# A change to a kernel

A Trainium2 kernel in raw Bass. Each change is traced through the code before it is run; then its result is given, and at the end why.

## The inputs

From the reference program:

~~~python
kernel_name = 'mk_prb_d1_jaxref_r8_82943a'
_drawn_inputs = setup_inputs
def setup_inputs(seed: int=0):
    np.random.seed(seed)
    _w = jnp.asarray
    def _L0_attn_setup():
        import jax, jax.numpy as jnp
        import numpy as np
        EPS_RMS = 1.1920929e-07
        def rms_norm(x):
            ms = jnp.mean(jnp.square(x), axis=-1, keepdims=True)
            return x * jax.lax.rsqrt(ms + EPS_RMS)
        def parallel_prefix_matmul(M):
            B, T = (M.shape[0], M.shape[1])
            T_pad = 1 << (T - 1).bit_length()
            if T_pad != T:
                eye = jnp.broadcast_to(jnp.eye(2, dtype=M.dtype), (B, T_pad - T, M.shape[2], 2, 2))
                M = jnp.concatenate([M, eye], axis=1)
            S = M
            stride = 1
            while stride < T_pad:
                prod = jnp.matmul(S[:, stride:], S[:, :T_pad - stride])
                S = jnp.concatenate([S[:, :stride], prod], axis=1)
                stride *= 2
            return S[:, :T]
        key = jax.random.key(seed)
        k1, k2, k3, k4 = jax.random.split(key, 4)
        B, T, D, k = (4, 256, 128, 32)
        x = jax.random.normal(k1, (B, T, D), dtype=jnp.float32)
        W_m = jax.random.normal(k2, (k * 4, D), dtype=jnp.float32) / np.sqrt(D)
        v_vec = jax.random.normal(k3, (k, 2, 1), dtype=jnp.float32) * 0.02
        W_proj = jax.random.normal(k4, (D, k * 2), dtype=jnp.float32) / np.sqrt(k * 2)
        out_scale = jnp.ones((D,), dtype=jnp.float32)
        return {'x': x, 'W_m': W_m, 'v_vec': v_vec, 'W_proj': W_proj, 'out_scale': out_scale}
    _L0_attn_in = _L0_attn_setup()
    def _L0_ffn_setup():
        import jax, jax.numpy as jnp
        import numpy as np
        N_EMBD = 128
        N_STATE = 512
        key = jax.random.key(seed)
        k_x, k_w1, k_b1, k_w2, k_b2 = jax.random.split(key, 5)
        x = jax.random.normal(k_x, (4, 256, N_EMBD), dtype=jnp.float32)
        w1 = jax.random.normal(k_w1, (N_EMBD, N_STATE), dtype=jnp.float32) * (1.0 / np.sqrt(N_EMBD))
        b1 = jax.random.normal(k_b1, (N_STATE,), dtype=jnp.float32) * 0.02
        w2 = jax.random.normal(k_w2, (N_STATE, N_EMBD), dtype=jnp.float32) * (1.0 / np.sqrt(N_STATE))
        b2 = jax.random.normal(k_b2, (N_EMBD,), dtype=jnp.float32) * 0.02
        return {'x': x, 'w1': w1, 'b1': b1, 'w2': w2, 'b2': b2}
    _L0_ffn_in = _L0_ffn_setup()
    _d = {'L0_attn_x': _L0_attn_in['x'], 'L0_attn_W_m': _L0_attn_in['W_m'], 'L0_attn_v_vec': _L0_attn_in['v_vec'], 'L0_attn_W_proj': _L0_attn_in['W_proj'], 'L0_attn_out_scale': _L0_attn_in['out_scale'], 'L0_ffn_w1': _L0_ffn_in['w1'], 'L0_ffn_b1': _L0_ffn_in['b1'], 'L0_ffn_w2': _L0_ffn_in['w2'], 'L0_ffn_b2': _L0_ffn_in['b2']}
    _x0 = _d['L0_attn_x']
    _d['L0_attn_x'] = jax.random.normal(jax.random.fold_in(jax.random.key(seed), 1), (16, 256, 128), dtype=_x0.dtype)
    del _x0
    return _d
def setup_inputs(seed=0):
    import zlib
    import numpy as np
    out = dict(_drawn_inputs(seed))
    spreads = {'L0_attn_out_scale': (1.0, 0.6)}
    factors = {'L0_attn_W_m': 8.0,
     'L0_attn_v_vec': 8.0,
     'L0_attn_W_proj': 8.0,
     'L0_ffn_b1': 8.0,
     'L0_ffn_b2': 5.83}
    for name, (base, spread) in spreads.items():
        noise = np.random.default_rng([zlib.crc32(name.encode()), seed]).standard_normal(out[name].shape)
        drawn = base * np.exp(spread * noise) if base else spread * noise
        out[name] = jnp.asarray(drawn.astype(out[name].dtype))
    for name, factor in factors.items():
        out[name] = (out[name] * factor).astype(out[name].dtype)
    return out
~~~

## The kernel

This version passes the check below. Lines that stand in the diff are not repeated here, as marked.

~~~python
# ... lines 1 to 3 stand in the diff
F32 = mybir.dt.float32
F32R = mybir.dt.float32r
ALU = mybir.AluOpType
ACT = mybir.ActivationFunctionType
LN_EPS = 1e-5
RMS_EPS = 1.1920929e-07
NORM_FLOOR = 1e-6
RSQRT_MAGIC = float(0x5F1FFFF9)
RSQRT_A, RSQRT_B = 0.703952253, 0.703952253 * 2.38924456
RSQRT_C = 1.5 + 3e-7
WARM_UP = 12
def block_kernel(nc, x, W_m, v_vec, W_proj, out_scale, w1, b1, w2, b2, out):
    B, T, D = x.shape
    K = v_vec.shape[0]
    NH = w1.shape[1]
    P = 128
    G = P // K
    NB = B // G
    NT = T // P
    NJ = NB * NT
    HC = NH // P
    IJ = 4
    CH = G * P
    L = 8
    S = T // L
    CT = P // L
    assert (P, G, NJ, D, NT) == (128, 4, 8, 128, 2) and K * G == P and S == 32
    x_v = x.rearrange("(g b) (h p) d -> b h p g d", g=G, p=P)
    out_v = out.rearrange("(g b) (h p) d -> b h p g d", g=G, p=P)
    ctx = ExitStack()
    with ctx:
        def sb(name, shape, dt=F32):
            return ctx.enter_context(nc.sbuf_tensor(name, shape, dt))
        def sem(name):
            return ctx.enter_context(nc.semaphore(name))
        ident = sb("ident", [P, P])
        wmT = sb("wmT", [P, IJ * K])
        w1_sb = sb("w1_sb", [P, NH])
        w1_hi = sb("w1_hi", [P, NH], F32R)
        w1_lo = sb("w1_lo", [P, NH], F32R)
# ... lines 44 to 52 stand in the diff
        stats = sb("stats", [P, NJ, G, 6])
        mv = sb("mv", [P, NJ, G, 2])
        sd = sb("sd", [P, NJ, G])
        rstd = sb("rstd", [P, NJ, G])
        nmr = sb("nmr", [P, NJ, G])
        ms_a = sb("ms_a", [P, NJ, G])
        ms_b = sb("ms_b", [P, NJ, G])
        floor = sb("floor", [P, NJ, G])
        xT = sb("xT", [P, 4, CH])
        xT_hi = sb("xT_hi", [P, 4, CH], F32R)
        xT_lo = sb("xT_lo", [P, 4, CH], F32R)
        sq = sb("sq", [P, 2, G, IJ, K])
# ... lines 65 to 70 stand in the diff
        rb = sb("rb", [P, 2 * G, K])
        winv = sb("winv", [P, 2, G, K])
        Mn = sb("Mn", [P, 2, IJ, G, K])
        MT = sb("MT", [P, NB, L, IJ, S])
        ST = sb("ST", [P, NB, L, 2, 2, S])
        PR = sb("PR", [P, 2, 2, 2, 2, 2, S])
        CP = sb("CP", [P, 2, 2, 2, 2, S // 2])
        SEG2 = sb("SEG2", [P, 2, 2, 2, S // 2])
        SEG4 = sb("SEG4", [P, 2, 2, 2, S // 4])
        SEG8 = sb("SEG8", [P, 2, 2, 2, S // 8])
# ... lines 81 to 86 stand in the diff
        x_loaded = [sem(f"x_loaded{j}") for j in range(NJ)]
        wm_loaded, w1_loaded, w2_loaded = sem("wm_loaded"), sem("w1_loaded"), sem("w2_loaded")
        b_loaded, wp_loaded, v_loaded = sem("b_loaded"), sem("wp_loaded"), sem("v_loaded")
        out_stored = sem("out_stored")
# ... lines 91 to 97 stand in the diff
        m_done, sq_ready = sem("m_done"), sem("sq_ready")
        nsq_step, nsq_ready, rsqrt_step = sem("nsq_step"), sem("nsq_ready"), sem("rsqrt_step")
        winv_ready, mn_ready = sem("winv_ready"), sem("mn_ready")
        mt_done, mt_ready = sem("mt_done"), sem("mt_ready")
        prod_ready, state_ready = sem("prod_ready"), sem("state_ready")
        seg_step, h_ready = sem("seg_step"), sem("h_ready")
        f1_done, gelu_ready = sem("f1_done"), sem("gelu_ready")
# ... lines 105 to 117 stand in the diff
                sp.dma_start(x_sb[:, j], x_v[j // NT, j % NT]).then_inc(x_loaded[j], 16)
                if j == 1:
                    sp.dma_start(wmT[:, :], W_m).then_inc(wm_loaded, 16)
                    sp.dma_start(w1_sb[:, :], w1).then_inc(w1_loaded, 16)
                if j == 3:
                    sp.dma_start(b1_sb[:, :], b1).then_inc(b_loaded, 16)
            sp.dma_start(b2_sb[:, :], b2.rearrange("(a d) -> a d", a=1).broadcast_to([P, D])).then_inc(b_loaded, 16)
            sp.dma_start(w2_sb[:, :, :], w2.rearrange("(c p) e -> p c e", p=P)).then_inc(w2_loaded, 16)
# ... lines 126 to 136 stand in the diff
            nc.gpsimd.memset(ident[:, :], 0.0).then_inc(zeroed, 1)
            pool.wait_ge(zeroed, 1)
# ... lines 139 to 173 stand in the diff
                act.wait_ge(mv_ready, p + 1)
                js = slice(2 * p, 2 * p + 2)
                nc.scalar.activation(sd[:, js], mv[:, js, :, 1], ACT.Sqrt, bias=LN_EPS).then_inc(sd_ready, 1)
            def take_xT(j):
# ... lines 178 to 183 stand in the diff
                nc.scalar.copy(xT_hi[:, j % 4], ps[T_BANK[j % 2]][:, :]).then_inc(hi_ready, 1)
            def squares(j):
                act.wait_ge(m_done, j + 1)
                if j >= 2:
# ... lines 188 to 194 stand in the diff
                last.then_inc(xn_ready, 1)
            def take_MT(j):
                lane = (j % NT) * CT
                act.wait_ge(mt_done, j + 1)
                src = ps[M_BANK[j % 2]][:, :].rearrange("p (a c l) -> p a l c", a=IJ, l=L)
                dst = MT[:, j // NT, :, :, lane:lane + CT].rearrange("p l a c -> p a l c")
                nc.scalar.copy(dst, src).then_inc(mt_ready, 1)
            def gelus(j, blocks=range(HC)):
                for c in blocks:
                    act.wait_ge(f1_done, HC * j + c + 1)
                    nc.scalar.activation(g_sb[:, c, j], ps[F_BANK[c % 2]][:, :], ACT.Gelu,
                                         bias=b1_sb[:, c:c + 1]).then_inc(gelu_ready, 1)
            std_dev(0)
            normalise_x(1)
# ... lines 209 to 245 stand in the diff
            def matrices(j):
                pe.wait_ge(xT_ready, j + 1)
                if j == 0:
                    pe.wait_ge(wm_loaded, 16)
                if j >= 2:
                    pe.wait_ge(mt_ready, j - 1)
                for g in range(G):
                    mm = nc.tensor.matmul(ps[M_BANK[j % 2]][:, g * P:(g + 1) * P], xT[:, j % 4, g * P:(g + 1) * P],
                                          wmT[:, :], start=True, stop=True)
                mm.then_inc(m_done, 1)
            def transpose_M(j):
                pe.wait_ge(mn_ready, j + 1)
                for a in range(IJ):
                    mm = nc.tensor.transpose(ps[M_BANK[j % 2]][:, a * P:(a + 1) * P], Mn[:, j % 2, a], ident[:, :])
                mm.then_inc(mt_done, 1)
            def ffn_in(j, blocks=range(HC)):
                if j == 0:
                    pe.wait_ge(w1_ready, 1)
                pe.wait_ge(hi_ready, j + 1)
                for c in blocks:
                    if HC * j + c >= 2:
                        pe.wait_ge(gelu_ready, HC * j + c - 1)
                    bank, cols = ps[F_BANK[c % 2]], slice(c * P, (c + 1) * P)
                    nc.tensor.matmul(bank[:, :], w1_hi[:, cols], xT_hi[:, j % 4], start=True, stop=False)
                    nc.tensor.matmul(bank[:, :], w1_lo[:, cols], xT_hi[:, j % 4], start=False, stop=False)
                    if c == 0:
                        pe.wait_ge(lo_ready, j + 1)
                    nc.tensor.matmul(bank[:, :], w1_hi[:, cols], xT_lo[:, j % 4], start=False,
                                     stop=True).then_inc(f1_done, 1)
            def ffn_out(j):
                bank = ps[O_BANK[j]]
                if j == 0:
                    pe.wait_ge(w2_loaded, 16)
                pe.wait_ge(gelu_ready, HC * (j + 1))
# ... lines 280 to 286 stand in the diff
                for g in range(G):
                    for c in range(HC):
# ... lines 289 to 301 stand in the diff
                nc.tensor.matmul(ps[F_BANK[0]][:, 0:P], ident[:, :], ident[:, :], start=True, stop=True)
            transpose_x(0)
# ... lines 304 to 351 stand in the diff
                nc.vector.reciprocal(rstd[:, js], sd[:, js]).then_inc(rstd_ready, 1)
                dve.wait_ge(rstd_ready, p + 1)
                nc.vector.scalar_tensor_tensor(nmr[:, js], mv[:, js, :, 0], -1.0, rstd[:, js],
                                               ALU.mult, ALU.mult).then_inc(nmr_ready, 1)
            def normalise_x(j):
# ... lines 357 to 369 stand in the diff
                nc.vector.tensor_tensor(sq2[:, :, :, :], s4[:, :, 0:2], s4[:, :, 2:4], ALU.add).then_inc(nsq_step, 1)
                tick()
                dve.wait_ge(nsq_step, 2 * p + 1)
# ... lines 373 to 405 stand in the diff
                    if j >= 2:
                        dve.wait_ge(mt_done, j - 1)
                    src = ps[M_BANK[j % 2]][:, :].rearrange("p (g a k) -> p a g k", g=G, a=IJ)
# ... lines 409 to 418 stand in the diff
                    done = counted("seg", seg_step, nc.vector.tensor_tensor(
                        tmp[:, k, :, :, 0:n], later[:, k].unsqueeze(1).broadcast_to([P, 2, 2, n]),
                        earlier[:, :, k].unsqueeze(2).broadcast_to([P, 2, 2, n]), ALU.mult))
                    yield
                dve.wait_ge(seg_step, done)
                done = counted("seg", seg_step, nc.vector.tensor_tensor(dst, tmp[:, 0, :, :, 0:n],
                                                                        tmp[:, 1, :, :, 0:n], ALU.add))
                yield
                dve.wait_ge(seg_step, done)
            def carry(dst, tmp, mat, vec):
                n = dst.shape[-1]
                done = counted("seg", seg_step, nc.vector.tensor_tensor(
                    tmp[:, :, :, 0:n], mat, vec.unsqueeze(2).broadcast_to([P, 2, 2, n]), ALU.mult))
                yield
                dve.wait_ge(seg_step, done)
                done = counted("seg", seg_step, nc.vector.tensor_tensor(dst, tmp[:, 0, :, 0:n], tmp[:, 1, :, 0:n],
                                                                        ALU.add))
                yield
                dve.wait_ge(seg_step, done)
            def scan(b):
                dve.wait_ge(mt_ready, NT * (b + 1))
                state = counted("state", state_ready, nc.vector.tensor_copy(
                    ST[:, b, 0], MT[:, b, 0].rearrange("p (i c) s -> p c i s", i=2)))
                yield
                for l in range(1, L):
                    pr = PR[:, b % 2, l % 2]
                    m = MT[:, b, l].rearrange("p (i k) s -> p i (k s)", i=2)
                    st = ST[:, b, l - 1].rearrange("p c k s -> p c (k s)")
                    dve.wait_ge(state_ready, state)
                    prod = counted("prod", prod_ready, nc.vector.tensor_tensor(
                        pr.rearrange("p i c k s -> p i c (k s)"), m.unsqueeze(2).broadcast_to([P, 2, 2, 2 * S]),
                        st.unsqueeze(1).broadcast_to([P, 2, 2, 2 * S]), ALU.mult))
                    yield
                    dve.wait_ge(prod_ready, prod)
                    state = counted("state", state_ready, nc.vector.tensor_tensor(
                        ST[:, b, l].rearrange("p c i s -> p i c s"), pr[:, :, :, 0], pr[:, :, :, 1], ALU.add))
                    yield
                tot, hs = ST[:, b, L - 1], HS[:, b]
                s2, s4, s8, cp, hp = SEG2[:, b % 2], SEG4[:, b % 2], SEG8[:, b % 2], CP[:, b % 2], HP[:, b % 2]
                dve.wait_ge(state_ready, state)
                yield from compose(s2, cp, tot[:, :, :, 1::2], tot[:, :, :, 0::2])
                yield from compose(s4, cp, s2[:, :, :, 1::2], s2[:, :, :, 0::2])
                yield from compose(s8, cp, s4[:, :, :, 1::2], s4[:, :, :, 0::2])
                if b == 0:
                    dve.wait_ge(hs_ready, 1)
                for q in range(S // 8 - 1):
                    yield from carry(hs[:, :, 8 * q + 8:8 * q + 9], hp, s8[:, :, :, q:q + 1],
                                     hs[:, :, 8 * q:8 * q + 1])
                yield from carry(hs[:, :, 4::8], hp, s4[:, :, :, 0::2], hs[:, :, 0::8])
                yield from carry(hs[:, :, 2::4], hp, s2[:, :, :, 0::2], hs[:, :, 0::4])
                yield from carry(hs[:, :, 1::2], hp, tot[:, :, :, 0::2], hs[:, :, 0::2])
                lp = MT[:, b].rearrange("p l a s -> p (l a s)").rearrange("p (c l r s) -> p c l r s", c=2, l=L, r=2)
                for c in range(2):
                    done = counted("seg", seg_step, nc.vector.tensor_tensor(
                        lp[:, c], ST[:, b, :, c],
                        hs[:, c].unsqueeze(1).unsqueeze(1).broadcast_to([P, L, 2, S]), ALU.mult))
                    yield
                dve.wait_ge(seg_step, done)
                nc.vector.tensor_tensor(h[:, b].rearrange("p i (c l) -> p l i c", l=L), lp[:, 0], lp[:, 1],
                                        ALU.add).then_inc(h_ready, 1)
                yield
            def output(j):
                dve.wait_ge(y_done, j + 1)
# ... lines 482 to 535 stand in the diff
_OUTS = [((16, 256, 128), 'float32')]
def kernel(**inputs):
    import numpy as _np
    import concourse.bacc as _bacc
    from concourse import mybir as _mybir
    from concourse.bass_utils import run_bass_kernel_spmd as _run
    nc = _bacc.Bacc("TRN2", target_bir_lowering=False, num_devices=1)
    laid = dict(inputs)
    laid['L0_attn_W_m'] = _np.asarray(inputs['L0_attn_W_m']).reshape(32, 4, 128).transpose(2, 1, 0).reshape(128, 128)
    laid['L0_attn_W_proj'] = _np.asarray(inputs['L0_attn_W_proj']).reshape(128, 32, 2).transpose(1, 2, 0)
    laid['L0_ffn_b1'] = _np.asarray(inputs['L0_ffn_b1']).reshape(4, 128).T
    arrays, args = {}, []
    for name in _INS:
        a = _np.ascontiguousarray(laid[name])
        arrays[f"in_{name}_dram"] = a
        args.append(nc.dram_tensor(f"in_{name}_dram", a.shape, _mybir.dt.from_np(a.dtype), kind="ExternalInput").ap())
    for i, (shape, dtype) in enumerate(_OUTS):
        dt = _mybir.dt.from_np(_np.dtype(dtype))
        args.append(nc.dram_tensor(f"out_{i}_dram", shape, dt, kind="ExternalOutput").ap())
    block_kernel(nc, *args)
    r = _run(nc, [arrays], core_ids=[0])
    got = tuple(r.results[0][f"out_{i}_dram"] for i in range(len(_OUTS)))
    return got[0]
~~~

## The check

Each version is built for the chip and then run in the instruction-level simulator with its race detector on. The run must end, and the outputs must be finite and agree with the reference within bounds. A version can fail by a data race, a semaphore race, a deadlock, NaN or inf, wrong values, a read of memory that it has not written, or a refusal by the build. The simulator fills memory that was never written with NaN and refuses most reads of bytes that still belong to an earlier tile.

## Change 1, to the kernel above

~~~diff
--- before.py
+++ after.py
@@ -1,3 +1,4 @@
+import itertools
 from contextlib import ExitStack
 import concourse.bass as bass
 from concourse import mybir
@@ -44,9 +45,9 @@
         w2_sb = sb("w2_sb", [P, HC, D])
         b1_sb = sb("b1_sb", [P, HC])
         b2_sb = sb("b2_sb", [P, D])
-        wp_rep = sb("wp_rep", [P, 2, D])
+        wp_rep = sb("wp_rep", [P, D])
         osc_sb = sb("osc_sb", [P, D])
-        wp_bd = sb("wp_bd", [P, 2, G * D])
+        wp_bd = sb("wp_bd", [P, 2, D])
         v_sb = sb("v_sb", [P, 2])
         x_sb = sb("x_sb", [P, NJ, G, D])
         xn = sb("xn", [P, NJ, G, D])
@@ -65,6 +66,8 @@
         sq2 = sb("sq2", [P, 2 * G, 2, K])
         nsq0 = sb("nsq0", [P, 2 * G, K])
         nsq = sb("nsq", [P, 2 * G, K])
+        vv = sb("vv", [P, 2, 4 * G])
+        lv = sb("lv", [P, 4, 4 * G])
         ry = sb("ry", [P, 2 * G, K])
         ry1 = sb("ry1", [P, 2 * G, K])
         ra = sb("ra", [P, 2 * G, K])
@@ -81,6 +84,7 @@
         HP = sb("HP", [P, 2, 2, 2, S // 2])
         HS = sb("HS", [P, NB, 2, S])
         h = sb("h", [P, NB, 2, T])
+        hr = sb("hr", [P, NB, 2, T])
         g_sb = sb("g_sb", [P, HC, NJ, CH])
         ps = [ctx.enter_context(nc.psum_tensor(f"bank{i}", [P, CH], F32)) for i in range(8)]
         T_BANK, M_BANK, F_BANK, O_BANK = (0, 1), (2, 3), (4, 5), (6, 7, 6, 7, 0, 1, 2, 3)
@@ -91,7 +95,7 @@
         zeroed, ident_ready = sem("zeroed"), sem("ident_ready")
         bn_done, mv_ready, sd_ready = sem("bn_done"), sem("mv_ready"), sem("sd_ready")
         rstd_ready, nmr_ready, xn_ready = sem("rstd_ready"), sem("nmr_ready"), sem("xn_ready")
-        xn0_ready = sem("xn0_ready")
+        xn_dve_ready = sem("xn_dve_ready")
         ms_step, floor_ready, resid_ready = sem("ms_step"), sem("floor_ready"), sem("resid_ready")
         resid_half = sem("resid_half")
         xT_done, xT_ready, hi_ready, lo_ready = sem("xT_done"), sem("xT_ready"), sem("hi_ready"), sem("lo_ready")
@@ -105,13 +109,15 @@
         y_done, y_ready = sem("y_done"), sem("y_ready")
         w1hi_ready, w1_ready = sem("w1hi_ready"), sem("w1_ready")
         bd_zeroed, bd_ready = sem("bd_zeroed"), sem("bd_ready")
-        hs_ready = sem("hs_ready")
+        hs_ready, hr_ready = sem("hs_ready"), [sem(f"hr_ready{b}") for b in range(NB)]
+        var_ready = sem("var_ready")
+        DVE_XN, ACT_XN = (0, 2, 3), (1, 4, 5, 6, 7)
         block = ctx.enter_context(nc.Block())
         def wait_xn(eng, j):
-            if j == 0:
-                eng.wait_ge(xn0_ready, 1)
+            if j in DVE_XN:
+                eng.wait_ge(xn_dve_ready, DVE_XN.index(j) + 1)
             else:
-                eng.wait_ge(xn_ready, j)
+                eng.wait_ge(xn_ready, ACT_XN.index(j) + 1)
         @block.sync
         def _(sp):
             for j in range(NJ):
@@ -126,11 +132,28 @@
             sp.dma_start(osc_sb[:, :], out_scale.rearrange("(a d) -> a d", a=1).broadcast_to([P, D])
                          ).then_inc(wp_loaded, 16)
             for g in range(G):
-                sp.dma_start(wp_rep[g * K:(g + 1) * K, :, :], W_proj).then_inc(wp_loaded, 16)
+                i, q = g // 2, g % 2
+                sp.dma_start(wp_rep[g * K:(g + 1) * K, :], W_proj[:, i]).then_inc(wp_loaded, 16)
                 sp.dma_start(v_sb[g * K:(g + 1) * K, :], v_vec.rearrange("k i a -> k (i a)")).then_inc(v_loaded, 16)
-            for j in range(NJ):
+            def remap_h(b):
+                sp.wait_ge(h_ready, b + 1)
+                for g2 in range(2):
+                    for i in range(2):
+                        sp.dma_start(hr[64 * i:64 * i + 64, b, g2], h[64 * g2:64 * g2 + 64, b, i]
+                                     ).then_inc(hr_ready[b], 16)
+            def store(j):
                 sp.wait_ge(y_ready, j + 1)
                 sp.dma_start(out_v[j // NT, j % NT], x_sb[:, j]).then_inc(out_stored, 16)
+            remap_h(0)
+            remap_h(1)
+            store(0)
+            store(1)
+            remap_h(2)
+            store(2)
+            store(3)
+            remap_h(3)
+            for j in range(4, NJ):
+                store(j)
             sp.wait_ge(out_stored, 16 * NJ)
         @block.gpsimd
         def _(pool):
@@ -139,35 +162,67 @@
             nc.gpsimd.affine_select(out=ident[:, :], in_=ident[:, :], compare_op=ALU.not_equal, fill=1.0, base=0,
                                     pattern=[[-1, P]], channel_multiplier=1).then_inc(ident_ready, 1)
             nc.gpsimd.memset(wp_bd[:, :, :], 0.0).then_inc(bd_zeroed, 1)
-            for p in range(NB):
-                js = slice(2 * p, 2 * p + 2)
+            def floors(p, n, step):
+                js = slice(2 * p, 2 * (p + n))
                 pool.wait_ge(rstd_ready, p + 1)
                 nc.gpsimd.tensor_tensor(ms_a[:, js], mv[:, js, :, 1], rstd[:, js], ALU.mult).then_inc(ms_step, 1)
-                pool.wait_ge(ms_step, 2 * p + 1)
+                pool.wait_ge(ms_step, 2 * step + 1)
                 nc.gpsimd.tensor_tensor(ms_b[:, js], ms_a[:, js], rstd[:, js], ALU.mult).then_inc(ms_step, 1)
-                pool.wait_ge(ms_step, 2 * p + 2)
+                pool.wait_ge(ms_step, 2 * step + 2)
                 nc.gpsimd.tensor_scalar(floor[:, js], ms_b[:, js], NORM_FLOOR * NORM_FLOOR,
                                         RMS_EPS * NORM_FLOOR * NORM_FLOOR, ALU.mult, ALU.add).then_inc(floor_ready, 1)
-                for j in (2 * p, 2 * p + 1):
-                    wait_xn(pool, j)
-                    nc.gpsimd.tensor_tensor(x_sb[:, j], x_sb[:, j], xn[:, j], ALU.add).then_inc(resid_half, 1)
-            pool.wait_ge(bd_zeroed, 1)
-            pool.wait_ge(wp_loaded, 16 * (1 + G))
-            for g in range(G):
-                rows = slice(g * K, (g + 1) * K)
-                if g == 0:
-                    pool.wait_ge(resid_half, NJ)
-                else:
-                    pool.wait_ge(bd_ready, g)
-                nc.gpsimd.tensor_tensor(wp_bd[rows, :, g * D:(g + 1) * D], wp_rep[rows, :, :],
-                                        osc_sb[rows, :].unsqueeze(1).broadcast_to([K, 2, D]),
-                                        ALU.mult).then_inc(bd_ready, 1)
-            pool.wait_ge(bd_ready, G)
-            pool.wait_ge(b_loaded, 32)
-            for j in range(NJ):
+            def low_part(j):
+                pool.wait_ge(xT_ready, j + 1)
+                pool.wait_ge(hi_ready, j + 1)
+                if j >= 4:
+                    pool.wait_ge(f1_done, HC * (j - 3))
+                nc.gpsimd.tensor_tensor(xT_lo[:, j % 4], xT[:, j % 4], xT_hi[:, j % 4].bitcast(F32),
+                                        ALU.subtract).then_inc(lo_ready, 1)
+            def residual(j):
+                wait_xn(pool, j)
+                nc.gpsimd.tensor_tensor(x_sb[:, j], x_sb[:, j], xn[:, j], ALU.add).then_inc(resid_half, 1)
+            def add_b2(j):
                 pool.wait_ge(resid_half, j + 1)
                 nc.gpsimd.tensor_tensor(x_sb[:, j], x_sb[:, j], b2_sb[:, :].unsqueeze(1).broadcast_to([P, G, D]),
                                         ALU.add).then_inc(resid_ready, 1)
+            pool.wait_ge(w1_loaded, 16)
+            nc.gpsimd.tensor_copy(w1_hi[:, :], w1_sb[:, :]).then_inc(w1hi_ready, 1)
+            pool.wait_ge(w1hi_ready, 1)
+            nc.gpsimd.tensor_tensor(w1_lo[:, :], w1_sb[:, :], w1_hi[:, :].bitcast(F32),
+                                    ALU.subtract).then_inc(w1_ready, 1)
+            floors(0, 1, 0)
+            low_part(0)
+            low_part(1)
+            floors(1, 1, 1)
+            low_part(2)
+            low_part(3)
+            residual(0)
+            residual(1)
+            floors(2, 2, 2)
+            pool.wait_ge(bd_zeroed, 1)
+            pool.wait_ge(wp_loaded, 16 * (1 + G))
+            for r in range(G):
+                rows = slice(r * K, (r + 1) * K)
+                if r == 0:
+                    pool.wait_ge(resid_half, 2)
+                else:
+                    pool.wait_ge(bd_ready, r)
+                nc.gpsimd.tensor_tensor(wp_bd[rows, r % 2], wp_rep[rows, :], osc_sb[rows, :],
+                                        ALU.mult).then_inc(bd_ready, 1)
+            pool.wait_ge(bd_ready, G)
+            low_part(4)
+            low_part(5)
+            pool.wait_ge(b_loaded, 32)
+            for j in range(2):
+                add_b2(j)
+            residual(2)
+            residual(3)
+            low_part(6)
+            low_part(7)
+            for j in range(4, NJ):
+                residual(j)
+            for j in range(2, NJ):
+                add_b2(j)
         @block.scalar
         def _(act):
             def std_dev(p):
@@ -178,6 +233,7 @@
                 act.wait_ge(xT_done, j + 1)
                 if j >= 4:
                     act.wait_ge(m_done, j - 3)
+                    act.wait_ge(lo_ready, j - 3)
                 nc.scalar.copy(xT[:, j % 4], ps[T_BANK[j % 2]][:, :]).then_inc(xT_ready, 1)
                 if j >= 4:
                     act.wait_ge(f1_done, HC * (j - 3))
@@ -188,7 +244,7 @@
                     act.wait_ge(nsq_step, 2 * (j // 2) - 1)
                 nc.scalar.activation(sq[:, j % 2], ps[M_BANK[j % 2]][:, :], ACT.Square).then_inc(sq_ready, 1)
             def normalise_x(j):
-                act.wait_ge(nmr_ready, j // 2 + 1)
+                act.wait_ge(nmr_ready, min(j // 2, 2) + 1)
                 for g in range(G):
                     last = nc.scalar.activation(xn[:, j, g], x_sb[:, j, g], ACT.Identity, bias=nmr[:, j, g:g + 1],
                                                 scale=rstd[:, j, g:g + 1])
@@ -209,37 +265,52 @@
             take_xT(0)
             std_dev(1)
             take_xT(1)
-            normalise_x(2)
-            std_dev(2)
             squares(0)
             squares(1)
-            std_dev(3)
-            normalise_x(3)
+            act.wait_ge(b_loaded, 16)
+            gelus(0, (0, 1))
             take_xT(2)
             take_xT(3)
-            act.wait_ge(b_loaded, 32)
-            for p in range(NB):
-                gelus(2 * p)
-                take_MT(2 * p)
-                take_MT(2 * p + 1)
-                gelus(2 * p + 1, (0, 1))
-                if p + 1 < NB:
-                    squares(2 * p + 2)
-                    squares(2 * p + 3)
-                if p + 2 < NB:
-                    normalise_x(2 * p + 4)
-                gelus(2 * p + 1, (2, 3))
-                if p + 2 < NB:
-                    normalise_x(2 * p + 5)
-                    take_xT(2 * p + 4)
-                    take_xT(2 * p + 5)
+            gelus(0, (2, 3))
+            gelus(1)
+            take_MT(0)
+            take_MT(1)
+            normalise_x(4)
+            gelus(2, (0, 1))
+            squares(2)
+            squares(3)
+            gelus(2, (2, 3))
+            normalise_x(5)
+            take_xT(4)
+            take_xT(5)
+            gelus(3)
+            take_MT(2)
+            take_MT(3)
+            normalise_x(6)
+            gelus(4, (0, 1))
+            squares(4)
+            squares(5)
+            gelus(4, (2, 3))
+            normalise_x(7)
+            take_xT(6)
+            take_xT(7)
+            gelus(5)
+            take_MT(4)
+            take_MT(5)
+            gelus(6, (0, 1))
+            squares(6)
+            squares(7)
+            gelus(6, (2, 3))
+            gelus(7)
+            take_MT(6)
+            take_MT(7)
         @block.tensor
         def _(pe):
             def transpose_x(j):
                 wait_xn(pe, j)
                 if j >= 2:
+                    pe.wait_ge(xT_ready, j - 1)
                     pe.wait_ge(hi_ready, j - 1)
-                    pe.wait_ge(lo_ready, j - 1)
                 for g in range(G):
                     mm = nc.tensor.transpose(ps[T_BANK[j % 2]][:, g * P:(g + 1) * P], xn[:, j, g, :], ident[:, :])
                 mm.then_inc(xT_done, 1)
@@ -280,7 +351,7 @@
                 if j in (2, 3):
                     pe.wait_ge(y_ready, j - 1)
                 if j in (4, 5):
-                    pe.wait_ge(lo_ready, NJ)
+                    pe.wait_ge(xT_ready, NJ)
                     pe.wait_ge(hi_ready, NJ)
                 if j in (6, 7):
                     pe.wait_ge(mt_ready, NJ)
@@ -289,13 +360,13 @@
                         nc.tensor.matmul(bank[:, g * D:(g + 1) * D], g_sb[:, c, j, g * P:(g + 1) * P], w2_sb[:, c],
                                          start=(g == 0 and c == 0), stop=False, skip_group_check=True)
             def project(j):
-                pe.wait_ge(h_ready, j // NT + 1)
+                pe.wait_ge(hr_ready[j // NT], 16 * 4)
                 if j == 0:
                     pe.wait_ge(bd_ready, G)
                 bank, tok = ps[O_BANK[j]], slice((j % NT) * P, (j % NT + 1) * P)
-                for i in range(2):
-                    mm = nc.tensor.matmul(bank[:, :], h[:, j // NT, i, tok], wp_bd[:, i],
-                                          start=False, stop=(i == 1), skip_group_check=True)
+                for g2 in range(2):
+                    mm = nc.tensor.matmul(bank[:, g2 * 2 * D:(g2 + 1) * 2 * D], hr[:, j // NT, g2, tok],
+                                          wp_bd[:, :, :], start=False, stop=(g2 == 1), skip_group_check=True)
                 mm.then_inc(y_done, 1)
             pe.wait_ge(ident_ready, 1)
             for _ in range(WARM_UP):
@@ -304,48 +375,76 @@
             transpose_x(1)
             matrices(0)
             matrices(1)
+            ffn_in(0, (0, 1))
             transpose_x(2)
             transpose_x(3)
-            for p in range(NB):
-                ffn_in(2 * p)
-                transpose_M(2 * p)
-                transpose_M(2 * p + 1)
-                ffn_in(2 * p + 1, (0, 1))
-                if p + 1 < NB:
-                    matrices(2 * p + 2)
-                    matrices(2 * p + 3)
-                ffn_in(2 * p + 1, (2, 3))
-                if p + 2 < NB:
-                    transpose_x(2 * p + 4)
-                    transpose_x(2 * p + 5)
-                if p == 1:
-                    ffn_out(0)
-                    ffn_out(1)
-                if p == 2:
-                    project(0)
-                    project(1)
-                    ffn_out(2)
+            ffn_in(0, (2, 3))
+            ffn_in(1)
+            transpose_M(0)
+            transpose_M(1)
+            ffn_in(2, (0, 1))
+            matrices(2)
+            matrices(3)
+            ffn_in(2, (2, 3))
+            ffn_out(0)
+            transpose_x(4)
+            transpose_x(5)
+            ffn_in(3)
+            transpose_M(2)
+            transpose_M(3)
+            ffn_in(4, (0, 1))
+            matrices(4)
+            matrices(5)
+            ffn_in(4, (2, 3))
+            ffn_out(1)
+            transpose_x(6)
+            transpose_x(7)
+            project(0)
+            project(1)
+            ffn_in(5)
+            transpose_M(4)
+            transpose_M(5)
+            ffn_in(6, (0, 1))
+            matrices(6)
+            matrices(7)
+            ffn_in(6, (2, 3))
+            ffn_out(2)
             ffn_out(3)
             project(2)
             project(3)
-            for j in range(4, NJ):
-                ffn_out(j)
-            for j in range(4, NJ):
-                project(j)
+            ffn_in(7)
+            transpose_M(6)
+            transpose_M(7)
+            ffn_out(4)
+            ffn_out(5)
+            project(4)
+            project(5)
+            ffn_out(6)
+            ffn_out(7)
+            project(6)
+            project(7)
         @block.vector
         def _(dve):
-            steps = {"seg": 0, "prod": 0, "state": 0}
-            def moments(p, tick):
+            steps = {"seg": 0, "prod": 0, "state": 0, "rsqrt": 0}
+            def counted(name, sem, ins):
+                ins.then_inc(sem, 1)
+                steps[name] += 1
+                return steps[name]
+            def nothing():
+                pass
+            def moments(p):
                 for j in (2 * p, 2 * p + 1):
                     dve.wait_ge(x_loaded[j], 16)
                     for g in range(G):
                         nc.vector.bn_stats(stats[:, j, g], x_sb[:, j, g]).then_inc(bn_done, 1)
-                        tick()
+                        yield
                 for j in (2 * p, 2 * p + 1):
                     for g in range(G):
                         dve.wait_ge(bn_done, G * j + g + 1)
                         last = nc.vector.bn_aggr(mv[:, j, g], stats[:, j, g])
-                last.then_inc(mv_ready, 1)
+                        if (j, g) == (2 * p + 1, G - 1):
+                            last.then_inc(mv_ready, 1)
+                        yield
             def layernorm_scale(p):
                 js = slice(2 * p, 2 * p + 2)
                 dve.wait_ge(sd_ready, p + 1)
@@ -357,13 +456,7 @@
                 for g in range(G):
                     last = nc.vector.tensor_scalar(xn[:, j, g], x_sb[:, j, g], rstd[:, j, g:g + 1],
                                                    nmr[:, j, g:g + 1], ALU.mult, ALU.add)
-                last.then_inc(xn0_ready, 1)
-            def low_part(j):
-                dve.wait_ge(hi_ready, j + 1)
-                if j >= 4:
-                    dve.wait_ge(f1_done, HC * (j - 3))
-                nc.vector.tensor_tensor(xT_lo[:, j % 4], ps[T_BANK[j % 2]][:, :],
-                                        xT_hi[:, j % 4].bitcast(F32), ALU.subtract).then_inc(lo_ready, 1)
+                last.then_inc(xn_dve_ready, 1)
             def squared_norms(p, tick):
                 s4 = sq[:, :, :, :, :].rearrange("p j g a k -> p (j g) a k")
                 dve.wait_ge(sq_ready, 2 * p + 2)
@@ -373,33 +466,46 @@
                 nc.vector.tensor_tensor(nsq0[:, :, :], sq2[:, :, 0], sq2[:, :, 1], ALU.add).then_inc(nsq_step, 1)
                 tick()
                 dve.wait_ge(nsq_step, 2 * p + 2)
-                dve.wait_ge(floor_ready, p + 1)
+                dve.wait_ge(floor_ready, min(p, 2) + 1)
                 fl = floor[:, 2 * p:2 * p + 2].rearrange("p j g -> p (j g)").unsqueeze(2).broadcast_to([P, 2 * G, K])
                 nc.vector.tensor_tensor(nsq[:, :, :], nsq0[:, :, :], fl, ALU.max).then_inc(nsq_ready, 1)
                 tick()
+            def rsqrt(src, out, y0, y1, t0, t1, tick):
+                n = counted("rsqrt", rsqrt_step, nc.vector.tensor_scalar(
+                    y0.bitcast(mybir.dt.int32), src.bitcast(mybir.dt.int32), -0.5, RSQRT_MAGIC, ALU.mult, ALU.add))
+                tick()
+                for y, nxt, a, b in ((y0, y1, RSQRT_A, RSQRT_B), (y1, out, 0.5, RSQRT_C)):
+                    dve.wait_ge(rsqrt_step, n)
+                    n = counted("rsqrt", rsqrt_step,
+                                nc.vector.scalar_tensor_tensor(t0, y, -a, y, ALU.mult, ALU.mult))
+                    tick()
+                    dve.wait_ge(rsqrt_step, n)
+                    n = counted("rsqrt", rsqrt_step, nc.vector.tensor_tensor(t1, t0, src, ALU.mult))
+                    tick()
+                    dve.wait_ge(rsqrt_step, n)
+                    last = nc.vector.scalar_tensor_tensor(nxt, t1, b, y, ALU.add, ALU.mult)
+                    if nxt is y1:
+                        n = counted("rsqrt", rsqrt_step, last)
+                        tick()
+                return last
             def inverse_norms(p, tick):
                 dve.wait_ge(nsq_ready, p + 1)
-                nc.vector.tensor_scalar(ry[:, :, :].bitcast(mybir.dt.int32), nsq[:, :, :].bitcast(mybir.dt.int32),
-                                        -0.5, RSQRT_MAGIC, ALU.mult, ALU.add).then_inc(rsqrt_step, 1)
-                tick()
-                n = 6 * p + 1
-                out2 = winv[:, :, :, :].rearrange("p j g k -> p (j g) k")
-                for y, nxt, a, b in ((ry, ry1[:, :, :], RSQRT_A, RSQRT_B), (ry1, out2, 0.5, RSQRT_C)):
-                    dve.wait_ge(rsqrt_step, n)
-                    nc.vector.scalar_tensor_tensor(ra[:, :, :], y[:, :, :], -a, y[:, :, :], ALU.mult,
-                                                   ALU.mult).then_inc(rsqrt_step, 1)
-                    tick()
-                    dve.wait_ge(rsqrt_step, n + 1)
-                    nc.vector.tensor_tensor(rb[:, :, :], ra[:, :, :], nsq[:, :, :], ALU.mult).then_inc(rsqrt_step, 1)
-                    tick()
-                    dve.wait_ge(rsqrt_step, n + 2)
-                    last = nc.vector.scalar_tensor_tensor(nxt, rb[:, :, :], b, y[:, :, :], ALU.add, ALU.mult)
-                    if y is ry:
-                        last.then_inc(rsqrt_step, 1)
-                    else:
-                        last.then_inc(winv_ready, 1)
-                    tick()
-                    n += 3
+                rsqrt(nsq[:, :, :], winv[:, :, :, :].rearrange("p j g k -> p (j g) k"), ry[:, :, :], ry1[:, :, :],
+                      ra[:, :, :], rb[:, :, :], tick).then_inc(winv_ready, 1)
+                tick()
+            def late_scales(tick):
+                js = slice(4, NJ)
+                nc.vector.tensor_scalar(vv[:, 0], mv[:, js, :, 1].rearrange("p j g -> p (j g)"), LN_EPS, None,
+                                        ALU.add).then_inc(var_ready, 1)
+                tick()
+                dve.wait_ge(var_ready, 1)
+                rsqrt(vv[:, 0], rstd[:, js].rearrange("p j g -> p (j g)"), lv[:, 0], lv[:, 1], lv[:, 2], lv[:, 3],
+                      tick).then_inc(rstd_ready, 1)
+                tick()
+                dve.wait_ge(rstd_ready, 3)
+                nc.vector.scalar_tensor_tensor(nmr[:, js], mv[:, js, :, 0], -1.0, rstd[:, js],
+                                               ALU.mult, ALU.mult).then_inc(nmr_ready, 1)
+                tick()
             def normalise_M(p, tick):
                 dve.wait_ge(winv_ready, p + 1)
                 for j in (2 * p, 2 * p + 1):
@@ -409,10 +515,6 @@
                     w = winv[:, j % 2].unsqueeze(1).broadcast_to([P, IJ, G, K])
                     nc.vector.tensor_tensor(Mn[:, j % 2], src, w, ALU.mult).then_inc(mn_ready, 1)
                     tick()
-            def counted(name, sem, ins):
-                ins.then_inc(sem, 1)
-                steps[name] += 1
-                return steps[name]
             def compose(dst, tmp, later, earlier):
                 n = dst.shape[-1]
                 for k in range(2):
@@ -482,54 +584,47 @@
                 dve.wait_ge(resid_ready, j + 1)
                 nc.vector.tensor_tensor(x_sb[:, j].rearrange("p g d -> p (g d)"), ps[O_BANK[j]][:, :],
                                         x_sb[:, j].rearrange("p g d -> p (g d)"), ALU.add).then_inc(y_ready, 1)
-            def nothing():
+            for _ in moments(0):
                 pass
-            moments(0, nothing)
             layernorm_scale(0)
             dve.wait_ge(nmr_ready, 1)
             normalise_x(0)
-            moments(1, nothing)
+            for _ in moments(1):
+                pass
             layernorm_scale(1)
-            dve.wait_ge(w1_loaded, 16)
-            nc.vector.tensor_copy(w1_hi[:, :], w1_sb[:, :]).then_inc(w1hi_ready, 1)
-            low_part(0)
-            low_part(1)
-            dve.wait_ge(w1hi_ready, 1)
-            nc.vector.tensor_tensor(w1_lo[:, :], w1_sb[:, :], w1_hi[:, :].bitcast(F32),
-                                    ALU.subtract).then_inc(w1_ready, 1)
-            moments(2, nothing)
-            layernorm_scale(2)
-            moments(3, nothing)
-            layernorm_scale(3)
+            dve.wait_ge(nmr_ready, 2)
+            normalise_x(2)
+            normalise_x(3)
+            late = itertools.chain(moments(2), moments(3))
+            def tick():
+                next(late, None)
+                next(late, None)
+            squared_norms(0, tick)
+            inverse_norms(0, tick)
+            normalise_M(0, nothing)
+            for _ in late:
+                pass
+            dve.wait_ge(mv_ready, NB)
+            late_scales(nothing)
             dve.wait_ge(v_loaded, 16 * G)
             nc.vector.tensor_copy(HS[:, :, :, 0], v_sb[:, :].unsqueeze(1).broadcast_to([P, NB, 2])).then_inc(hs_ready, 1)
-            squared_norms(0, nothing)
-            inverse_norms(0, nothing)
-            normalise_M(0, nothing)
-            low_part(2)
-            low_part(3)
             for p in range(NB - 1):
                 scan_p = scan(p)
                 def tick():
                     next(scan_p, None)
-                tick()
+                for _ in range(6):
+                    tick()
                 squared_norms(p + 1, tick)
                 inverse_norms(p + 1, tick)
                 normalise_M(p + 1, tick)
-                if p + 2 < NB:
-                    low_part(2 * p + 4)
-                    tick()
-                    low_part(2 * p + 5)
-                    tick()
-                    for _ in scan_p:
-                        pass
-                    if p >= 1:
-                        output(2 * p - 2)
-                        output(2 * p - 1)
-            scan_last = scan(NB - 1)
-            for _ in scan_last:
-                next(scan_p, None)
-            for j in range(2, NJ):
+                for _ in scan_p:
+                    pass
+                if p >= 1:
+                    output(2 * p - 2)
+                    output(2 * p - 1)
+            for _ in scan(NB - 1):
+                pass
+            for j in range(4, NJ):
                 output(j)
 _INS = ['L0_attn_x', 'L0_attn_W_m', 'L0_attn_v_vec', 'L0_attn_W_proj', 'L0_attn_out_scale',
         'L0_ffn_w1', 'L0_ffn_b1', 'L0_ffn_w2', 'L0_ffn_b2']
~~~

### Trace

1. The diff, in order.
 - Buffers: `wp_rep` to [P,D], `wp_bd` to [P,2,D]; new `vv`, `lv`, `hr`.
 - Semaphores: `xn0_ready` becomes `xn_dve_ready`; new `hr_ready[b]`, `var_ready`; `wait_xn` splits j into (0,2,3) and (1,4,5,6,7).
 - Sync: `wp_rep` rows take one i; `remap_h` and `store` interleaved.
 - Pool: takes the w1 split, `low_part`, `floors(p, n, step)`; new order of residual, `wp_bd` and b2 work.
 - Scalar: `lo_ready` wait in `take_xT`, `nmr_ready` count capped, new order, `b_loaded` wait 32 to 16.
 - Tensor: transpose waits, `project` on `hr`, new order.
 - Vector: `moments` a generator, shared `rsqrt`, `late_scales`, new order.

2. Space. `hr` adds 8192 bytes, `vv` and `lv` 384; `wp_rep` loses 512, `wp_bd` 3072: +4992.
 - `g_sb` 65536, `x_sb`+`xn` 32768, three xT 24576, `MT`+`ST` 32768, `h`+`hr` 16384: 172032.
 - ident, wmT, w1 set, w2, b1, b2, wp_rep, osc, wp_bd, v: 13336 - 1536 = 11800 (512+512+6144+2048+16+512+512+512+1024+8 = 11800, which is the right figure).
 - stats, mv and six small ones: 1792. sq, sq2, nsq0, nsq: 8192. vv, lv 384. ry, ry1, ra, rb 4096. winv 1024, Mn 4096, PR 4096, CP 1024, SEGs 896, HP 512, HS 1024.
 - Total 210968 bytes. The Trainium skill (SBUF) gives about 208 KiB usable, 212992. It fits by about 2 KB.

3. Is the remapped projection the same sum? `hr[64i+32q+k, b, g2]` comes from `h[64*g2+32q+k, b, i]`, so group 2*g2+q. `wp_bd[rows, r % 2]` with r = 2i+q holds W_proj[k, i] times the scale in column block q. The output columns `g2*2D + q*D` get the sum over i and k for group 2*g2+q. That equals the old block-diagonal product. The zero blocks come from the memset, awaited by `bd_zeroed`. Four DMAs raise each `hr_ready[b]` and the wait is for 64, the whole total. Correct.

4. `wait_xn` order. The vector queue normalises 0, 2, 3 and scalar 1, 4, 5, 6, 7. The indices match the increments. `normalise_x(4)` waits `nmr_ready` 3, raised by `late_scales`. Closed.

5. `rsqrt` chain. A call counts 1+3+2 = 6 steps and returns the last, which raises `winv_ready` or `rstd_ready`. First call 1 to 6, `late_scales` 7 to 12, then 13 on. Each read of t0, t1 or y1 has a wait on n. `nxt is y1` holds only in the first round. In `late_scales`, `var_ready` covers `vv`, `mv_ready` 4 covers `mv`, `rstd_ready` 3 covers `rstd`. `mv` strides 8 and 2 over j and g merge to 16 elements. Closed.

6. Pool `low_part`. It reads `xT` and `xT_hi`, both SBUF, so the ban on PSUM is kept. Reuse of slot 0 at j=4: `take_xT(4)` waits `m_done` 1, `lo_ready` 1, `f1_done` 4; `low_part(4)` waits `f1_done` 4. At j=7: `lo_ready` 4, `f1_done` 16. T banks: only scalar reads the transposed x in them now, and `transpose_x(2)` waits `xT_ready` 1 and `hi_ready` 1; `ffn_out(4)` waits both at 8. Closed.

7. Pool steps. `floors(2, 2, 2)` waits `ms_step` 5 and 6, after four earlier increments; `floor_ready` reaches 3, which `min(p, 2) + 1` asks for. `add_b2(0)` and `(1)` wait `resid_half` 1 and 2; 3 to 8 follow `residual(2)` to `(7)`. Pool itself waits `b_loaded` for 32.

8. Does any queue lock?
 - `ffn_in(0, (0, 1))` needs `w1_ready` and `lo_ready` 1, both early on Pool, whose inputs are the w1 load, rstd and `take_xT(0)`.
 - `project(0)` needs scan 0, which needs `mt_ready` 2, and `normalise_M(1)`, whose `matrices(2)`/`(3)` are earlier on the tensor queue.
 - `ffn_out(2)` waits `y_ready` 1 from `output(0)`, after scan 1 and `normalise_M(2)`; these need `matrices(4)`, `(5)` and `transpose_M(2)`, `(3)`, all earlier.
 - Sync: `remap_h(1)` precedes `store(0)`, and scan 1 ends before `output(0)`; `remap_h(2)` precedes `store(2)`, and scan 2 ends before `output(2)`.
 - No cycle.

9. The changed wait `act.wait_ge(b_loaded, 16)`. Who increments `b_loaded`? Two DMAs on the sync queue: `sp.dma_start(b1_sb[:, :], b1).then_inc(b_loaded, 16)` at j == 3, and `sp.dma_start(b2_sb[:, :], ...).then_inc(b_loaded, 16)` after the loop. The total is 32. Is there a wait on the sync queue between them? The loop issues x loads 4 to 7 and then b2, with no `wait_ge`. Both can be in flight together.
 - The Trainium skill (DMA: Bandwidth & Descriptors) says that each SDMA engine raises the count by its own +1 as its share lands, that completion is not FIFO per issuing engine, and that two in-flight DMAs on one semaphore can let a wait for 16 pass before the first has landed.
 - With numbers: b1 at 12 of 16 and b2 at 4 of 16 makes 16, and the wait passes with part of `b1_sb` missing.
 - The reader is `gelus(0, (0, 1))`, with `bias=b1_sb[:, c:c + 1]`. Do its other waits cover b1? `f1_done` 1 follows `w1_loaded`, `hi_ready` and `lo_ready`; none comes from the b1 load. x loads 4 to 7 have their own semaphores and are not awaited before b2 is issued.
 - The old wait for 32 was met only when both were complete. The new one can be met by a mix of increments.

10. Other shared DMA semaphores. `wp_loaded` is awaited at 80 of 80, `v_loaded` at 64 of 64, `out_stored` at its total. Only `b_loaded` has a partial wait.

11. Weighing. The layout, space, reuse and queue order hold. The one fault is the wait for 16 on a semaphore that two unordered DMAs raise to 32. It stands in the program on every schedule as an ambiguous wait, while an actual stale read of `b1_sb` depends on timing. The expected first failure is a semaphore race reported at `b_loaded`; a data race on `b1_sb` is the weaker second reading.

Verdict before the run: it fails with a semaphore race (chance of passing: 7 in 100).

### Result

The version failed with a semaphore race.

~~~text
SemaphoreRace: Activation (I-235) waits for semaphore $111 b_loaded >= 16, which can be met by SP (I-58) (incremented it to 16) and also by SP (I-63) (incremented it to 32): on hardware the wait may pass after either.
~~~

## Trying a fix

Step 9 found this fault. Activation I-235 is `act.wait_ge(b_loaded, 16)`; SP I-58 is the b1 load, SP I-63 the b2 load, both on semaphore $111. The repair is to give b2 its own count, keeping the early wait for b1; Pool then waits for b2 alone.

~~~diff
--- before.py
+++ after.py
@@ -112,4 +112,5 @@
         hs_ready, hr_ready = sem("hs_ready"), [sem(f"hr_ready{b}") for b in range(NB)]
         var_ready = sem("var_ready")
+        b2_loaded = sem("b2_loaded")
         DVE_XN, ACT_XN = (0, 2, 3), (1, 4, 5, 6, 7)
         block = ctx.enter_context(nc.Block())
@@ -128,5 +129,5 @@
                 if j == 3:
                     sp.dma_start(b1_sb[:, :], b1).then_inc(b_loaded, 16)
-            sp.dma_start(b2_sb[:, :], b2.rearrange("(a d) -> a d", a=1).broadcast_to([P, D])).then_inc(b_loaded, 16)
+            sp.dma_start(b2_sb[:, :], b2.rearrange("(a d) -> a d", a=1).broadcast_to([P, D])).then_inc(b2_loaded, 16)
             sp.dma_start(w2_sb[:, :, :], w2.rearrange("(c p) e -> p c e", p=P)).then_inc(w2_loaded, 16)
             sp.dma_start(osc_sb[:, :], out_scale.rearrange("(a d) -> a d", a=1).broadcast_to([P, D])
@@ -213,5 +214,5 @@
             low_part(4)
             low_part(5)
-            pool.wait_ge(b_loaded, 32)
+            pool.wait_ge(b2_loaded, 16)
             for j in range(2):
                 add_b2(j)
~~~

`b_loaded` now has one source and a total of 16, so the Activation wait can be met only by all of b1. `b2_loaded` also totals 16, and Pool waits for it before `add_b2`, the only printed reader of `b2_sb`. The patch adds one semaphore and no SBUF bytes, and moves no wait within its queue. The remaining risk is a second fault in the large reordering or in left-out lines; the queue and slot counts appear sound, so a pass is likely. Chance of passing: 88 in 100.

The patched version passed the check.

The run confirms that one semaphore per load removes the reported race and that no second fault shows in the check; the patched version was not run on a chip. The patch cures the fault: each wait asks for the full count of one load. It gives up nothing of the change, since scalar still starts the gelus without waiting for b2, and Pool no longer waits for b1, which it does not read. The printed code shows no other place to mend.

## Why change 1 failed

The rule that decides the case is on the Trainium skill's page "DMA: Bandwidth & Descriptors": engines post their +1 separately, completion is not FIFO per issuing engine, and two DMAs in flight on one semaphore can fill each other's count. Before the change, the wait for the full total of 32 protected the gelus.

By that page a chip could be harmed too: `bias=b1_sb[:, c:c + 1]` could read partitions not yet loaded. No version was run on a chip, so how often that happens is not known.

The trace in hindsight. The forecast before the run of change 1 was right. Step 9 decided it, and step 10 rightly isolated it: `wp_loaded` is awaited at 80 of 80, `v_loaded` at 64 of 64 and `out_stored` at 128 of 128.

One side figure in step 2 is false: "13336 - 1536" is not the old subtotal less the saving. The two shrunken buffers lose 512 + 3072 = 3584 bytes, so the old subtotal was 15384, and 15384 - 3584 = 11800. The item-by-item sum of 11800 is right, and nothing later rests on the slip. The recount of step 2 gives 210968 bytes, about 2 KB under about 208 KiB. The `rsqrt` count of 6 per call in step 5 and the `ms_step` waits of 5 and 6 in step 7 also hold.

The patched version keeps the layout, the `hr` remap and the queue orders and passes, which bears out steps 2 and 8 on space and deadlock for the build and simulator.

To carry over. When a change leaves a wait on a DMA semaphore below its total, by lowering the count or by adding a DMA, list every DMA that raises the semaphore. If one that the wait does not mean to count can be in flight with the counted ones before the wait has passed, the partial count does not show that the counted ones have landed. If it is issued only after that wait, or only after the counted ones are complete, the partial wait is safe.
